# A change to a kernel

A Trainium2 kernel in Tile. Each change is traced through the code before it is run; then its result is given, and at the end why.

## The kernel

This version passes the check below.

~~~python
from collections import defaultdict
from contextlib import ExitStack
import concourse.bass as bass
import concourse.tile as tile
from concourse import mybir
from concourse.masks import make_identity
from concourse._compat import with_exitstack
F32 = mybir.dt.float32
I32 = mybir.dt.int32
AF = mybir.ActivationFunctionType
ALU = mybir.AluOpType
AX = mybir.AxisListType
PSUM = bass.MemoryType.PSUM
DRAM = bass.MemoryType.DRAM
@with_exitstack
def kernel_body(
    ctx: ExitStack,
    tc: tile.TileContext,
    x: bass.AP,
    src: bass.AP,
    mask: bass.AP,
    wqT: bass.AP,
    bq: bass.AP,
    wkT: bass.AP,
    bk: bass.AP,
    wvT: bass.AP,
    bv: bass.AP,
    lut: bass.AP,
    gate_idxT: bass.AP,
    up_idxT: bass.AP,
    down_idxT: bass.AP,
    out: bass.AP,
):
    nc = tc.nc
    P = 128
    B, C, T = x.shape
    HEADS, D = 16, 16
    LUT = lut.shape[0]
    INTER = gate_idxT.shape[1]
    NEG = 1.0e6
    EPS = 1e-5
    QK = 0.25
    NCH = T // P
    NCC = C // P
    NK = B * NCC
    NU = 2 * NK
    NH = T // P
    NO = (INTER + P - 1) // P
    AHEAD = 7
    NSTEP = NCH * NU
    PIECE = INTER // 4
    FIRST = 3
    ctx.enter_context(tc.manual_schedule())
    cpool = ctx.enter_context(tc.tile_pool(name="const", bufs=1))
    wpool = ctx.enter_context(tc.tile_pool(name="ffnw", bufs=1))
    rpool = ctx.enter_context(tc.tile_pool(name="res", bufs=2))
    xpool = ctx.enter_context(tc.tile_pool(name="xT", bufs=3))
    dpool = ctx.enter_context(tc.tile_pool(name="dram", bufs=1, space=DRAM))
    ps_a = ctx.enter_context(tc.tile_pool(name="ps_a", bufs=2, space=PSUM))
    ps_b = ctx.enter_context(tc.tile_pool(name="ps_b", bufs=4, space=PSUM))
    ident = cpool.tile([P, P], F32, tag="ident", name="ident")
    make_identity(nc, ident)
    eps = cpool.tile([P, 1], F32, tag="eps", name="eps")
    nc.vector.memset(eps, EPS)
    lut_b = cpool.tile([P, LUT], F32, tag="lut", name="lut_b")
    lut_x = cpool.tile([P, LUT // 2], I32, tag="lutx", name="lut_x")
    wg = wpool.tile([P, NH, INTER], F32, tag="wg", name="wg")
    wu = wpool.tile([P, NH, INTER], F32, tag="wu", name="wu")
    mcomp = cpool.tile([P, B, 32], F32, tag="mcomp", name="mcomp")
    x2_d = [dpool.tile([P, T], F32, tag=f"x2_{k}", name=f"x2_{k}") for k in range(NK)]
    def row_stats(pool, mv, xt, name):
        st = pool.tile([P, 6], F32, tag="bn", name=f"bn_{name}")
        nc.vector.bn_stats(st, xt)
        nc.vector.bn_aggr(mv, st)
    def row_rstd(mv, rstd, nmr):
        nc.scalar.activation(rstd, mv[:, :, 1], AF.Sqrt, bias=eps)
        nc.vector.reciprocal(rstd, rstd)
        nc.vector.scalar_tensor_tensor(nmr, mv[:, :, 0], -1.0, rstd, ALU.mult, ALU.mult)
    lut_i = lut_b.bitcast(I32)
    def look_up(pool, dst, it, name):
        rows, n = it.shape
        v = nc.vector
        def new(tag):
            return pool.tile([P, PIECE], I32, tag=tag, name=f"{tag}_{name}")[:rows, :n]
        m, ops = [], []
        def low():
            m.append(new("b0"))
            v.tensor_scalar(m[0], it, 31, 31, ALU.logical_shift_left, ALU.arith_shift_right)
        def bit(i):
            m.append(new(f"b{i}"))
            v.tensor_scalar(m[i], it, 1 << i, None, ALU.bitwise_and)
        ops.append(low)
        for i in range(1, 4):
            ops.append(lambda i=i: bit(i))
        d = dst.bitcast(I32)
        got = {}
        def leaf(k, to):
            a, c = lut_x[:rows, k : k + 1], lut_i[:rows, 2 * k : 2 * k + 1]
            v.tensor_scalar(to, m[0], a, c, ALU.bitwise_and, ALU.bitwise_xor)
            got[k] = to
        def join(level, k, k2):
            v.copy_predicated(got[k], m[level], got[k2])
        ops.append(lambda: leaf(0, d))
        ops.append(lambda: leaf(1, new("ta")))
        ops.append(lambda: join(1, 0, 1))
        ops.append(lambda: leaf(2, new("tb")))
        ops.append(lambda: leaf(3, new("ta")))
        ops.append(lambda: join(1, 2, 3))
        ops.append(lambda: join(2, 0, 2))
        ops.append(lambda: leaf(4, new("tb")))
        ops.append(lambda: leaf(5, new("ta")))
        ops.append(lambda: join(1, 4, 5))
        ops.append(lambda: leaf(6, new("tc")))
        ops.append(lambda: leaf(7, new("ta")))
        ops.append(lambda: join(1, 6, 7))
        ops.append(lambda: join(2, 4, 6))
        ops.append(lambda: join(3, 0, 4))
        return ops
    xTs = {}
    mvs = cpool.tile([P, NK, 2], F32, tag="mvs", name="mvs")
    rstds = cpool.tile([P, NK], F32, tag="rstds", name="rstds")
    nmrs = cpool.tile([P, NK], F32, tag="nmrs", name="nmrs")
    x2s, xns = {}, {}
    x3pool = []
    def load_x2(k):
        x2s[k] = rpool.tile([P, T], F32, tag="x2", name=f"x2t_{k}", bufs=4)
        nc.sync.dma_start(x2s[k], x2_d[k])
        return x2s[k]
    def stats2(k):
        row_stats(rpool, mvs[:, k, :], x2s.pop(k), f"f{k}")
    def rstd2(lo, hi):
        at = slice(4 * lo, 4 * hi)
        row_rstd(mvs[:, at, :], rstds[:, at], nmrs[:, at])
    def norm2(k):
        xns[k] = rpool.tile([P, T], F32, tag="xn2", name=f"xn2_{k}", bufs=2)
        nc.vector.tensor_scalar(
            xns[k], x2s.pop(k), rstds[:, k : k + 1], nmrs[:, k : k + 1], ALU.mult, ALU.add
        )
    def turn2(k):
        n, t = divmod(k, 4)
        if t == 0:
            pool = xpool if n % 4 < FIRST else x3pool[0]
            xTs[n] = pool.tile([P, NH, 4 * P], F32, tag="xT", name=f"xT_{n}")
        if n < FIRST:
            pt = ps_b.tile([P, 512], F32, tag="b", name=f"pt_{k}")
        else:
            pt = ps_a.tile([P, 2, 512], F32, tag="a", name=f"pt_{k}")[:, 0, :]
        xn = xns.pop(k)
        for h in range(NH):
            nc.tensor.transpose(pt[:, h * P : (h + 1) * P], xn[:, h * P : (h + 1) * P], ident)
        nc.scalar.copy(xTs[n][:, :, t * P : (t + 1) * P], pt.rearrange("p (h r) -> p h r", r=P))
    with ExitStack() as att:
        ac = att.enter_context(tc.tile_pool(name="att_const", bufs=1))
        p1 = att.enter_context(tc.tile_pool(name="att1", bufs=1))
        p2 = att.enter_context(tc.tile_pool(name="att2", bufs=2))
        pp = att.enter_context(tc.tile_pool(name="att_p", bufs=3))
        lp = att.enter_context(tc.tile_pool(name="lookup", bufs=1))
        wq = ac.tile([P, NCC, C], F32, tag="wq", name="wq")
        wk = ac.tile([P, NCC, C], F32, tag="wk", name="wk")
        wv = ac.tile([P, NCC, C], F32, tag="wv", name="wv")
        bvb = ac.tile([P, C], F32, tag="bvb", name="bvb")
        rows = ac.tile([B * NCH + 2 * NCC, P], F32, tag="rows", name="rows")
        cols = ac.tile([P, B * NCH + 2 * NCC], F32, tag="cols", name="cols")
        bqc = cols[:, B * NCH : B * NCH + NCC]
        bkc = cols[:, B * NCH + NCC : B * NCH + 2 * NCC]
        mrows = ac.tile([P, T], F32, tag="mrows", name="mrows")
        mq16, mk16 = mrows[0:B], mrows[32 : 32 + B]
        ones = mrows[96:104]
        mv1 = ac.tile([P, NK, 2], F32, tag="mv1", name="mv1")
        rstd1 = ac.tile([P, NK], F32, tag="rstd1", name="rstd1")
        nmr1 = ac.tile([P, NK], F32, tag="nmr1", name="nmr1")
        qps = [ac.tile([P, T], F32, tag=f"qp{i}", name=f"qp{i}") for i in range(4)]
        kps = [ac.tile([P, T], F32, tag=f"kp{i}", name=f"kp{i}") for i in range(4)]
        vas = [ac.tile([P, NCH, HEADS, 32], F32, tag=f"va{i}", name=f"va{i}") for i in range(2)]
        qds = [dpool.tile([8, 32, T], F32, tag=f"qd{i}", name=f"qd{i}") for i in range(2)]
        kds = [dpool.tile([8, 32, T], F32, tag=f"kd{i}", name=f"kd{i}") for i in range(2)]
        def times(row, n):
            return row.rearrange("p (o t) -> p o t", o=1).to_broadcast([1, n, T])
        xss = {}
        def load_xs(b):
            for o in range(NCC):
                xss[b, o] = rpool.tile([P, T], F32, tag="x2", name=f"xs_{b}_{o}", bufs=4)
                nc.sync.dma_start(xss[b, o], x[b, o * P : (o + 1) * P, :])
        def stats1(b):
            for o in range(NCC):
                row_stats(p2, mv1[:, b * NCC + o, :], xss.pop((b, o)), f"a{b}_{o}")
        def rstd1_of(lo, hi):
            at = slice(lo * NCC, hi * NCC)
            row_rstd(mv1[:, at, :], rstd1[:, at], nmr1[:, at])
        inp = {}
        def load_b(b):
            xn = p2.tile([P, NCC, T], F32, tag="xn", name=f"xn_{b}")
            nc.sync.dma_start(xn, x[b].rearrange("(o p) t -> p o t", p=P))
            cx = p2.tile([P, NCC, T], F32, tag="ctx", name=f"ctx_{b}")
            nc.sync.dma_start(cx, src[b].rearrange("(o p) t -> p o t", p=P))
            mb = p2.tile([P, T], F32, tag="mb", name=f"mb_{b}")
            nc.sync.dma_start(mb, mask[b, 0].partition_broadcast(P))
            inp[b] = (cx, xn, mb)
        def norm1(b, eng):
            xn = inp[b][1]
            for o in range(NCC):
                i = b * NCC + o
                eng.tensor_scalar(
                    xn[:, o, :], xn[:, o, :], rstd1[:, i : i + 1], nmr1[:, i : i + 1],
                    ALU.mult, ALU.add,
                )
        def set_ones(i):
            t = vas[i].rearrange("p c (h e) d -> p c h e d", e=2)
            for e in range(2):
                nc.gpsimd.memset(t[:, :, :, e, 16 * (1 - e) : 16 * (2 - e)], 1.0)
        cx0 = p2.tile([P, NCC, T], F32, tag="ctx", name="ctx_0")
        xn0 = p2.tile([P, NCC, T], F32, tag="xn", name="xn_0")
        mb0 = p2.tile([P, T], F32, tag="mb", name="mb_0")
        inp[0] = (cx0, xn0, mb0)
        for o in range(NCC):
            nc.sync.dma_start(xn0[:, o, :], x[0, o * P : (o + 1) * P, :])
        nc.scalar.dma_start(wk, wkT.rearrange("(o p) n -> p o n", p=P))
        nc.scalar.dma_start(cx0, src[0].rearrange("(o p) t -> p o t", p=P))
        nc.sync.dma_start(mk16, mask[:, 0, :])
        nc.sync.dma_start(mb0, mask[0, 0].partition_broadcast(P))
        w0 = pp.tile([P, 4, NCC, P], F32, tag="pt", name="w0")
        nc.gpsimd.memset(w0, 0.0)
        nc.gpsimd.memset(ones, 1.0)
        brow = pp.tile([P, P], F32, tag="pt", name="brow")
        nc.vector.memset(brow, 0.0)
        nc.vector.memset(brow[0:64, 16:P:32], NEG / QK)
        for i in range(2):
            nc.vector.memset(brow[64:P, 16 + i : P : 32], 1.0)
        mbk = pp.tile([P, T], F32, tag="pt", name="mbk")
        nc.sync.dma_start(mbk, mask[0, 0].partition_broadcast(P))
        nc.sync.dma_start(wq, wqT.rearrange("(o p) n -> p o n", p=P))
        for i, w in enumerate((bq, bk)):
            for e in range(2):
                at = 64 * i + 32 * e
                nc.gpsimd.dma_start(
                    brow[at : at + 1].rearrange("o (j e d) -> o j e d", e=2, d=D)[:, :, 0],
                    w[0:P].rearrange("(o j e d) -> o j e d", o=1, e=2, d=D)[:, :, e],
                )
        n = B * NCH
        nc.gpsimd.dma_start(rows[0:n], mask.rearrange("b o (c p) -> (b o c) p", p=P))
        for i, w in enumerate((bq, bk)):
            at = n + NCC * i
            nc.gpsimd.dma_start(rows[at : at + NCC], w.rearrange("(o p) -> o p", p=P))
        nc.gpsimd.dma_start(mq16, mask[:, 0, :])
        nc.scalar.dma_start(wv, wvT.rearrange("(o p) n -> p o n", p=P))
        nc.scalar.dma_start(bvb, bv.partition_broadcast(P))
        nc.scalar.dma_start(lut_b, lut.partition_broadcast(P))
        zeros = rpool.tile([P, T], F32, tag="rb", name="zeros", bufs=1)
        nc.gpsimd.memset(zeros, 0.0)
        def fill_rows():
            for i in (1, 0):
                nc.gpsimd.dma_start(kds[i][:, 18:32, :], zeros[0 : 8 * 14])
                nc.gpsimd.dma_start(qds[i][:, 17:32, :], zeros[0 : 8 * 15])
                nc.gpsimd.dma_start(kds[i][:, 17, :], ones)
        def load_mcomp():
            for h in range(8):
                nc.gpsimd.dma_start(
                    mcomp[16 * h : 16 * (h + 1)],
                    mask[:, 0, :].rearrange("b (a f) -> a b f", f=32),
                )
        def pad(i, e):
            w = (wk, wq)[i]
            to = w0[:, 2 * i + e].rearrange("p o (j r) -> p o j r", r=32)[:, :, :, 0:16]
            of = w[:, :, 0:P].rearrange("p o (j e d) -> p o j e d", e=2, d=D)[:, :, :, e]
            if i == 0:
                nc.vector.tensor_copy(to, of)
            else:
                nc.vector.tensor_scalar(to, of, QK, None, ALU.mult)
        def first_tile(which, e):
            i, to, m = (0, kps[e], mbk) if which == "k" else (1, qps[e], mb0)
            ps = ps_b.tile([P, 512], F32, tag="b", name=f"p{which}_first{e}")
            for o in range(NCC):
                nc.tensor.matmul(
                    ps, w0[:, 2 * i + e, o, :], inp[0][i][:, o, :],
                    start=(o == 0), stop=(o == NCC - 1),
                )
            at = 64 * (1 - i) + 32 * e
            nc.vector.scalar_tensor_tensor(to, ps, bcol[:, at : at + 1], m, ALU.add, ALU.mult)
        def warm(n):
            for _ in range(n):
                ps = ps_b.tile([P, 512], F32, tag="b", name="warm")
                nc.tensor.transpose(ps[:, :P], ident, ident)
        warm(60)
        nc.vector.tensor_scalar(mk16, mk16, -1.0, None, ALU.add)
        nc.sync.dma_start(mbk[16:P:32, :], times(mk16[0:1], 4))
        nc.sync.dma_start(mbk[17:P:32, :], ones[0:4])
        for o in range(NCC):
            row_stats(p2, mv1[:, o, :], xn0[:, o, :], f"a0_{o}")
        pad(0, 0)
        rstd1_of(0, 1)
        norm1(0, nc.vector)
        pad(1, 0)
        pc = ps_b.tile([P, 512], F32, tag="b", name="pbrow")
        nc.tensor.transpose(pc[:, :P], brow, ident)
        bcol = pp.tile([P, P], F32, tag="pt", name="bcol")
        nc.vector.tensor_copy(bcol[:, 64:P], pc[:, 64:P])
        nc.vector.tensor_scalar(bcol[:, 0:64], pc[:, 0:64], QK, None, ALU.mult)
        first_tile("k", 0)
        first_tile("q", 0)
        pc = ps_b.tile([P, 512], F32, tag="b", name="pcols")
        n += 2 * NCC
        nc.tensor.transpose(pc[:, :n], rows[:n], ident[:n, :n])
        nc.vector.tensor_copy(cols, pc[:, :n])
        nc.vector.tensor_scalar(bqc, bqc, QK, None, ALU.mult)
        nc.vector.tensor_scalar(mq16, mq16, NEG, None, ALU.mult)
        def lut_diff():
            pairs = lut_i.rearrange("p (k two) -> p two k", two=2)
            nc.vector.tensor_tensor(lut_x, pairs[:, 0], pairs[:, 1], ALU.bitwise_xor)
        nat = {}
        def project(k, which):
            b, oc = divmod(k, NCC)
            cx, xn, mb = inp[b]
            w, src_t = (wk, cx) if which == "k" else (wq, xn)
            ps = ps_b.tile([P, 512], F32, tag="b", name=f"p{which}_{k}")
            for o in range(NCC):
                nc.tensor.matmul(
                    ps, w[:, o, oc * P : (oc + 1) * P], src_t[:, o, :],
                    start=(o == 0), stop=(o == NCC - 1),
                )
            t = p1.tile([P, T], F32, tag=f"nat{which}", name=f"nat{which}_{k}")
            if which == "k":
                nc.scalar.activation(t, ps, AF.Identity, bias=bkc[:, oc : oc + 1])
            else:
                nc.scalar.activation(t, ps, AF.Identity, bias=bqc[:, oc : oc + 1], scale=QK)
            nc.gpsimd.tensor_tensor(t, t, mb, ALU.mult)
            nat[which, k] = t
        def send(k, which):
            b = k // NCC
            d, m16 = (kds, mk16) if which == "k" else (qds, mq16)
            nc.sync.dma_start(d[k % 2][:, 16, :], times(m16[b : b + 1], 8))
            nc.sync.dma_start(d[k % 2][:, 0:16, :], nat.pop((which, k)))
        def fetch(k, e):
            i = 2 * (k % 2) + e
            for d, tiles in ((kds, kps), (qds, qps)):
                nc.sync.dma_start(tiles[i], d[k % 2].rearrange("(j e) r t -> e j r t", e=2)[e])
        def project_v(k, i):
            b, half = divmod(k, 2)
            cx = inp[b][0]
            c = 2 * half + i
            ps = ps_b.tile([P, 512], F32, tag="b", name=f"pv_{b}_{c}")
            for o in range(NCC):
                nc.tensor.matmul(
                    ps[:, :C], cx[:, o, c * P : (c + 1) * P], wv[:, o, :],
                    start=(o == 0), stop=(o == NCC - 1),
                )
            vt = p2.tile([P, C], F32, tag="vt", name=f"vt_{b}_{c}")
            nc.scalar.copy(vt, ps[:, :C])
            nc.gpsimd.tensor_tensor(vt, vt, bvb, ALU.add)
            v4 = vt.rearrange("p (h e d) -> p e h d", e=2, d=D)
            a4 = vas[b % 2][:, c].rearrange("p (h e) d -> p e h d", e=2)
            m = cols[:, b * NCH + c : b * NCH + c + 1]
            for e in range(2):
                nc.gpsimd.tensor_scalar(
                    a4[:, e, :, 16 * e : 16 * e + 16], v4[:, e], m, None, ALU.mult
                )
        nms, pts, us = {}, {}, {}
        def scores(sa, sb):
            ua, ca = divmod(sa, NCH) if sa is not None else (None, None)
            ub, cb = divmod(sb, NCH) if sb is not None else (None, None)
            if ca == 0:
                nms[ua] = p2.tile([P, 4, NCH], F32, tag="nm", name=f"nm_{ua}")
            if sb is not None:
                pts[sb] = pp.tile([P, 4, T], F32, tag="pt", name=f"pt_{ub}_{cb}")
            pairs = []
            for half in range(2):
                pa = None
                pbs = {}
                if sa is not None:
                    pa = ps_a.tile([P, 2, 512], F32, tag="a", name=f"pa_{ua}_{ca}_{half}")
                for jj in range(2):
                    if sa is not None:
                        j = 2 * half + jj
                        at = slice(32 * j, 32 * j + 32)
                        nc.tensor.matmul(
                            pa[:, jj, :], qps[ua % 4][at, ca * P : (ca + 1) * P],
                            kps[ua % 4][at, :], start=True, stop=True,
                        )
                    if sb is not None:
                        j = 2 * (1 - half) + jj
                        at = slice(32 * j, 32 * j + 32)
                        pb = ps_b.tile([P, 512], F32, tag="b", name=f"pb_{ub}_{cb}_{j}")
                        nc.tensor.matmul(
                            pb, kps[ub % 4][at, cb * P : (cb + 1) * P],
                            qps[ub % 4][at, :], start=True, stop=True,
                        )
                        pbs[j] = pb
                pairs.append((half, pa, pbs))
            for half, pa, pbs in pairs:
                if pa is not None:
                    nc.vector.tensor_reduce(
                        nms[ua][:, 2 * half : 2 * half + 2, ca], pa, AX.X, ALU.max, negate=True
                    )
                for j, pb in pbs.items():
                    nc.scalar.activation(pts[sb][:, j, :], pb, AF.Exp)
        def turn_max(u):
            ps = ps_b.tile([P, 512], F32, tag="b", name=f"pmx_{u}")
            nm = nms.pop(u).rearrange("p j c -> p (j c)")
            nc.tensor.transpose(ps[: 4 * NCH, :P], nm, ident)
            mx = p2.tile([4 * NCH, P], F32, tag="mx", name=f"mx_{u}")
            nc.vector.tensor_copy(mx, ps[: 4 * NCH, :P])
            nc.gpsimd.dma_start(qps[u % 4][17 : P : 32, :].rearrange("j (c t) -> j c t", t=P), mx)
        def apply_v(u, half):
            k, e = divmod(u, 2)
            b, oc = divmod(k, NCC)
            ps = ps_b.tile([P, 512], F32, tag="b", name=f"pv_{u}_{half}")
            for i in range(2):
                c = 2 * half + i
                pt = pts.pop(NCH * u + c)
                for j in range(4):
                    nc.tensor.matmul(
                        ps[32 * j : 32 * j + 32, :], vas[b % 2][:, c, 8 * oc + 2 * j + e, :],
                        pt[:, j, :], start=(i == 0), stop=(i == 1),
                    )
            us[u, half] = rpool.tile([P, T], F32, tag=f"us{half}", name=f"us_{u}_{half}", bufs=5 - 4 * half)
            nc.scalar.copy(us[u, half], ps)
        dens, rbs = {}, {}
        def add_halves(u):
            a, b = us[u, 0], us.pop((u, 1))
            nc.gpsimd.tensor_tensor(a, a, b, ALU.add)
        def take_sums(k, e):
            if e == 0:
                dens[k] = rpool.tile([P, 32], F32, tag="den", name=f"den_{k}")
            s = us[2 * k + e, 0][16 * (1 - e) : P : 32, :]
            nc.sync.dma_start(
                dens[k][64 * e : 64 * e + 64, :], s.rearrange("j (a f) -> j a f", f=32)
            )
        def merge(k):
            a, b = us[2 * k, 0], us.pop((2 * k + 1, 0))
            for j in range(4):
                at = slice(32 * j + 16, 32 * j + 32)
                nc.sync.dma_start(a[at, :], b[at, :])
        def invert(k):
            d = dens[k]
            nc.vector.reciprocal(d, d)
            nc.vector.tensor_tensor(d, d, mcomp[:, k // NCC, :], ALU.mult)
        def send_sums(k):
            d = dens.pop(k)
            rd = dpool.tile([8, T], F32, tag=f"rd{k % 2}", name=f"rd_{k}")
            for e in range(2):
                nc.sync.dma_start(
                    rd.rearrange("(j e) t -> e j t", e=2)[e], d[64 * e : 64 * e + 64, :]
                )
            rbs[k] = rd
        def spread_sums(k):
            rb = rpool.tile([P, T], F32, tag="rb", name=f"rb_{k}", bufs=1)
            nc.sync.dma_start(
                rb, rbs[k].rearrange("h (o t) -> h o t", o=1).to_broadcast([8, 16, T])
            )
            b, oc = divmod(k, NCC)
            xr = rpool.tile([P, T], F32, tag="xr", name=f"xr_{k}", bufs=1)
            nc.sync.dma_start(xr, x[b, oc * P : (oc + 1) * P, :])
            rbs[k] = (rb, xr)
        def finish_rows(k):
            rb, xr = rbs.pop(k)
            u = us.pop((2 * k, 0))
            nc.gpsimd.tensor_tensor(rb, u, rb, ALU.mult)
            nc.gpsimd.tensor_tensor(xr, xr, rb, ALU.add)
            nc.sync.dma_start(x2_d[k], xr)
        lumps, after = defaultdict(list), defaultdict(list)
        for u in range(NU):
            lumps[4 * u + 2].append(lambda u=u: apply_v(u, 0))
            lumps[4 * u + 4].append(lambda u=u: apply_v(u, 1))
            after[4 * u + 5].append(lambda u=u: add_halves(u))
        lumps[-7].append(lambda: project(1, "k"))
        lumps[-6].append(lambda: project(1, "q"))
        after[-7].append(lambda: (pad(0, 1), pad(1, 1)))
        lumps[-5].append(lambda: first_tile("k", 1))
        lumps[-4].append(lambda: first_tile("q", 1))
        after[-6].append(lambda: send(1, "k"))
        after[-5].append(lambda: send(1, "q"))
        after[-2].append(lambda: fetch(1, 0))
        lumps[-1].append(lambda: project(2, "k"))
        lumps[0].append(lambda: project(2, "q"))
        after[1] += [lambda: send(2, "k"), lambda: send(2, "q")]
        for k in range(1, NK):
            t = 8 * k
            if k > 2:
                lumps[t - 21].append(lambda k=k: project(k, "q"))
                lumps[t - 17].append(lambda k=k: project(k, "k"))
                after[t - 19].append(lambda k=k: send(k, "q"))
                after[t - 15].append(lambda k=k: send(k, "k"))
            if k > 1:
                after[t - 12].append(lambda k=k: fetch(k, 0))
            after[t - 8].append(lambda k=k: fetch(k, 1))
        for k in range(NK):
            t = 8 * k
            after[t + 7].append(lambda k=k: take_sums(k, 0))
            after[t + 11].append(lambda k=k: (take_sums(k, 1), merge(k)))
            after[t + 13].append(lambda k=k: invert(k))
            after[t + 14].append(lambda k=k: send_sums(k))
            after[t + 17].append(lambda k=k: spread_sums(k))
            after[t + 19].append(lambda k=k: finish_rows(k))
        for u in range(NU):
            lumps[4 * u - 3].append(lambda u=u: turn_max(u))
        lumps[-3].append(lambda: project_v(0, 0))
        lumps[-2] += [lambda: project_v(0, 1), lambda: project_v(1, 0)]
        lumps[-1].append(lambda: project_v(1, 1))
        for k in range(2, NK):
            for i in range(2):
                lumps[8 * k - 15 + 4 * i].append(lambda k=k, i=i: project_v(k, i))
        for b in range(2, B):
            after[16 * b - 31].append(lambda b=b: load_b(b))
            after[16 * b - 25].append(lambda b=b: norm1(b, nc.gpsimd))
        stats_at = {1: -2, 2: 1, 3: 2, 4: 4, 5: 5}
        for b in range(6, B):
            stats_at[b] = 3 * (b - 6) + 9
        for b in range(1, B):
            if b > 2:
                after[stats_at[b] - 3].append(lambda b=b: load_xs(b))
            after[stats_at[b]].append(lambda b=b: stats1(b))
        for lo, hi in ((1, 2), (2, 6), (6, B)):
            after[stats_at[hi - 1] + (lo > 1)].append(lambda lo=lo, hi=hi: rstd1_of(lo, hi))
        after[-8] += [fill_rows, lambda: (load_xs(1), load_b(1), load_piece(lp, 0))]
        after[-7].append(lambda: set_ones(0))
        after[-4].append(lambda: set_ones(1))
        after[-2].append(lambda: norm1(1, nc.gpsimd))
        after[-2].append(lambda: load_xs(2))
        after[2].append(load_mcomp)
        after[-1].append(lut_diff)
        pieces = [
            (w, idx, h, k)
            for k in range(4)
            for w, idx in ((wg, gate_idxT), (wu, up_idxT))
            for h in range(NH)
        ]
        EARLY = 22
        its = {}
        def load_piece(pool, i):
            w, idx, h, k = pieces[i]
            it = pool.tile([P, PIECE], I32, tag="idx", name=f"idx_{i}", bufs=2)
            nc.sync.dma_start(it, idx[h * P : (h + 1) * P, k * PIECE : (k + 1) * PIECE])
            its[i] = it
        def lookups(pool, lo, hi):
            if lo not in its:
                load_piece(pool, lo)
            for i in range(lo, hi):
                w, idx, h, k = pieces[i]
                ops = look_up(pool, w[:, h, k * PIECE : (k + 1) * PIECE], its.pop(i), f"{i}")
                if i + 1 < hi:
                    load_piece(pool, i + 1)
                for op in ops:
                    op()
                    yield
        early = lookups(lp, 0, EARLY)
        busy = {s for s in stats_at.values()} | {4 * u - 3 for u in range(NU)}
        NT = 4 * FIRST
        turns = NSTEP - 2 * NT
        for i in range(16):
            after[turns - 9 - 3 * (16 - i)].append(lambda i=i: load_x2(i))
            after[turns - 5 - 3 * (16 - i)].append(lambda i=i: stats2(i))
            busy.add(turns - 5 - 3 * (16 - i))
        for i in range(NT):
            after[turns - 3 + 2 * i].append(lambda i=i: load_x2(i))
            after[turns + 2 * i].append(lambda i=i: norm2(i))
            lumps[turns + 1 + 2 * i].append(lambda i=i: turn2(i))
        after[turns - 6].append(lambda: rstd2(0, 4))
        for i in range(2):
            after[NSTEP - 3 + 2 * i].append(lambda i=i: load_x2(NT + i))
        for s in range(min(min(after), min(lumps)), NSTEP + 2):
            sa = s + AHEAD if 0 <= s + AHEAD < NSTEP else None
            sb = s if 0 <= s < NSTEP else None
            if sa is not None or sb is not None:
                scores(sa, sb)
            for fn in lumps.pop(s, ()):
                fn()
            for fn in after.pop(s, ()):
                fn()
            if s >= 0:
                n = 0 if s in stats_at.values() else 1 if s in busy or s > turns - 54 else 2
                for _ in range(n + (3 if sa is None else 0)):
                    next(early, None)
        for _ in early:
            pass
        for s in sorted(lumps):
            for fn in lumps[s]:
                fn()
        last = []
        for s in sorted(after):
            last += after[s]
    with ExitStack() as ffn:
        wd_pool = ffn.enter_context(tc.tile_pool(name="wd", bufs=1))
        xep = ffn.enter_context(tc.tile_pool(name="xe", bufs=2))
        x3pool.append(ffn.enter_context(tc.tile_pool(name="xT3", bufs=1)))
        first = ffn.enter_context(ExitStack())
        sp = first.enter_context(tc.tile_pool(name="ffns", bufs=1))
        lp = first.enter_context(tc.tile_pool(name="lookup2", bufs=1))
        f1 = first.enter_context(tc.tile_pool(name="ffn1", bufs=4))
        wd = wd_pool.tile([P, NO, T], F32, tag="wd", name="wd")
        sw = sp.tile([P, 3, 2, INTER], F32, tag="sw", name="sw")
        nblocks = NK // 4
        hds = [dpool.tile([NO, P, 4 * P], F32, tag=f"h{n}", name=f"h_{n}") for n in range(nblocks)]
        v = nc.vector
        def rows_of(o):
            return min(P, INTER - o * P)
        def store_h(n, o, ht, rows):
            nc.sync.dma_start(hds[n][o, :rows, :], ht[:rows])
        a11, a12 = wg[:, 0:2], wg[:, 2:4]
        a21, a22 = wu[:, 0:2], wu[:, 2:4]
        def combine_w(lo, hi):
            at = slice(lo, hi)
            s1, s2, s4 = (sw[:, i, :, at] for i in range(3))
            yield v.tensor_tensor(s1, a21[:, :, at], a22[:, :, at], ALU.add)
            yield v.tensor_tensor(s2, s1, a11[:, :, at], ALU.subtract)
            yield v.tensor_tensor(a21[:, :, at], a11[:, :, at], a21[:, :, at], ALU.subtract)
            yield v.tensor_tensor(s4, a12[:, :, at], s2, ALU.subtract)
        xes = {}
        def combine_x(p):
            x1, x2 = xTs[2 * p], xTs[2 * p + 1]
            b11, b21, b12, b22 = x1[:, 0:2], x1[:, 2:4], x2[:, 0:2], x2[:, 2:4]
            xe = xes[p] = xep.tile([P, 3, 2, 4 * P], F32, tag="xe", name=f"xe_{p}")
            yield v.tensor_tensor(xe[:, 0], b22, b12, ALU.subtract)
            yield v.tensor_tensor(b12, b12, b11, ALU.subtract)
            yield v.tensor_tensor(xe[:, 1], b22, b12, ALU.subtract)
            yield v.tensor_tensor(xe[:, 2], b21, xe[:, 1], ALU.subtract)
        def lookups_d():
            half = T // 2
            for o in range(NO):
                rows = rows_of(o)
                for i in range(2):
                    at = slice(i * half, (i + 1) * half)
                    it = lp.tile([P, PIECE], I32, tag="idx", name=f"idx_d{o}_{i}", bufs=2)
                    it = it[:rows, :half]
                    nc.sync.dma_start(it, down_idxT[o * P : o * P + rows, at])
                    for op in look_up(lp, wd[:rows, o, at], it, f"d{o}_{i}"):
                        op()
                        yield
        def between():
            yield from combine_w(P, 3 * P)
            yield from combine_w(3 * P, 5 * P)
            yield from lookups(lp, EARLY, 24)
            yield from combine_w(5 * P, 8 * P)
            ready.add(5)
            yield from lookups(lp, 24, len(pieces))
            yield from combine_w(8 * P, INTER)
            ready.add(8)
            yield from combine_w(0, P)
            yield from lookups_d()
        ready = set()
        todo = between()
        def fill(n):
            for _ in range(n):
                next(todo, None)
        def gate_up(n, o):
            rows = rows_of(o)
            at = slice(o * P, o * P + rows)
            ps = ps_a.tile([P, 2, 512], F32, tag="a", name=f"pgu_{n}_{o}")
            for i, w in enumerate((wg, wu)):
                for h in range(NH):
                    nc.tensor.matmul(
                        ps[:rows, i, :], w[:, h, at], xTs[n][:, h, :],
                        start=(h == 0), stop=(h == NH - 1),
                    )
            sg = rpool.tile([P, 4 * P], F32, tag="us0", name=f"sg_{n}_{o}", bufs=5)
            nc.scalar.activation(sg[:rows], ps[:rows, 0, :], AF.Silu)
            ht = f1.tile([P, 4 * P], F32, tag="ht", name=f"ht_{n}_{o}")
            v.tensor_tensor(ht[:rows], sg[:rows], ps[:rows, 1, :], ALU.mult)
            store_h(n, o, ht, rows)
        def unit(p, o, hooks):
            rows = rows_of(o)
            at = slice(o * P, o * P + rows)
            x1, x2, xe = xTs[2 * p], xTs[2 * p + 1], xes[p]
            b11, b21, b22, t1 = x1[:, 0:2], x1[:, 2:4], x2[:, 2:4], x2[:, 0:2]
            def product(i, a, b):
                ps = ps_b.tile([P, 512], F32, tag="b", name=f"p{i}_{p}_{o}")[:rows]
                for h in range(2):
                    nc.tensor.matmul(ps, a[:, h, at], b[:, h, :], start=h == 0, stop=h == 1)
                return ps
            def add(to, ps, other):
                v.tensor_tensor(to, ps, other, ALU.add)
            p1 = rpool.tile([P, 4 * P], F32, tag="us1", name=f"p1_{p}_{o}", bufs=1)[:rows]
            nc.scalar.copy(p1, product(1, a11, b11))
            w = rpool.tile([P, 4 * P], F32, tag="us0", name=f"w_{p}_{o}", bufs=5)[:rows]
            add(w, product(6, sw[:, 1], xe[:, 1]), p1)
            hooks[0]()
            fill(2)
            sg = rpool.tile([P, 4 * P], F32, tag="rb", name=f"sg_{p}_{o}", bufs=1)[:rows]
            add(sg, product(2, a12, b21), p1)
            nc.scalar.activation(sg, sg, AF.Silu)
            fill(3)
            r = rpool.tile([P, 4 * P], F32, tag="us0", name=f"r_{p}_{o}", bufs=5)[:rows]
            add(r, product(7, a21, xe[:, 0]), w)
            hooks[1]()
            fill(2)
            p5 = product(5, sw[:, 0], t1)
            add(w, p5, w)
            hb = f1.tile([P, 4 * P], F32, tag="ht", name=f"hb_{p}_{o}")[:rows]
            add(hb, p5, r)
            fill(2)
            ha = f1.tile([P, 4 * P], F32, tag="ht", name=f"ha_{p}_{o}")[:rows]
            add(ha, product(4, a22, xe[:, 2]), r)
            nc.gpsimd.tensor_tensor(ha, ha, sg, ALU.mult)
            store_h(2 * p, o, ha, rows)
            hooks[2]()
            fill(2)
            add(w, product(3, sw[:, 2], b22), w)
            nc.scalar.activation(w, w, AF.Silu)
            nc.gpsimd.tensor_tensor(hb, hb, w, ALU.mult)
            store_h(2 * p + 1, o, hb, rows)
            fill(3)
        order = [(p, o) for o in range(1, 8) for p in range(2)]
        order += [(p, o) for p in range(2) for o in range(8, NO)]
        order += [(p, o) for p in range(2, 4) for o in range(NO)]
        hooks = defaultdict(list)
        def turn_blocks(n, at):
            k = 4 * n
            def step(i):
                if i:
                    turn2(k + i - 1)
                if i < 8:
                    norm2(k + i)
                if i + 3 < 8:
                    load_x2(k + i + 3)
                if i == 8:
                    for _ in combine_x(n // 2):
                        pass
            for i in range(3):
                hooks[at - 1, 2].append(lambda i=i: load_x2(k + i))
            for i in range(9):
                hooks[at + i // 3, i % 3].append(lambda i=i: step(i))
        turn_blocks(4, order.index((1, 8)))
        turn_blocks(6, order.index((2, 2)))
        for i in range(8):
            k = 4 * 4 + 2 * i
            hooks[i, 0].append(lambda k=k: (load_x2(k), load_x2(k + 1)))
            hooks[i + 1, 0].insert(0, lambda k=k: (stats2(k), stats2(k + 1)))
        hooks[9, 1].append(lambda: rstd2(4, nblocks))
        norm2(4 * FIRST)
        norm2(4 * FIRST + 1)
        load_x2(4 * FIRST + 2)
        load_x2(4 * FIRST + 3)
        gate_up(0, 0)
        for fn in last:
            fn()
        turn2(4 * FIRST)
        turn2(4 * FIRST + 1)
        norm2(4 * FIRST + 2)
        norm2(4 * FIRST + 3)
        gate_up(1, 0)
        turn2(4 * FIRST + 2)
        turn2(4 * FIRST + 3)
        for _ in combine_x(0):
            pass
        fill(8)
        gate_up(2, 0)
        fill(10)
        gate_up(3, 0)
        for _ in combine_x(1):
            pass
        fill(2)
        def run(fns):
            for fn in fns:
                fn()
        hs = {}
        for i, (p, o) in enumerate(order):
            if p < 2 and o in (5, 8):
                while o not in ready:
                    fill(1)
            if (p, o) == (3, 2):
                parts = [xpool.tile([P, NH, 4 * P], F32, tag="xT", name=f"h0_{j}") for j in range(2)]
                parts.append(xep.tile([P, 3, 2, 4 * P], F32, tag="xe", name="h0_2")
                             .rearrange("p a b t -> p (a b) t"))
                hs[0] = []
                for j, part in enumerate(parts):
                    for q in range(4 * j, min(4 * j + 4, NO)):
                        hs[0].append(part[:, q - 4 * j, :])
                for j, part in enumerate(parts[:2]):
                    nc.sync.dma_start(part, hds[0][4 * j : 4 * j + 4].rearrange("o p t -> p o t"))
                nc.sync.dma_start(parts[2][:, 0:2], hds[0][8:10].rearrange("o p t -> p o t"))
                rows = rows_of(NO - 1)
                nc.sync.dma_start(parts[2][:rows, 2, :], hds[0][NO - 1, :rows, :])
            unit(p, o, [lambda i=i, j=j: run(hooks.pop((i, j), ())) for j in range(3)])
        for _ in todo:
            pass
        first.close()
        hp = ffn.enter_context(tc.tile_pool(name="ffnh", bufs=2))
        def load_h(n):
            h = hp.tile([P, NO, 4 * P], F32, tag="h", name=f"h_{n}")
            rows = rows_of(NO - 1)
            nc.sync.dma_start(h[:, 0 : NO - 1, :], hds[n][0 : NO - 1].rearrange("o p t -> p o t"))
            nc.sync.dma_start(h[:rows, NO - 1, :], hds[n][NO - 1, :rows, :])
            hs[n] = [h[:, o, :] for o in range(NO)]
        def down(n):
            xrs = [load_x2(4 * n + t) for t in range(4)]
            if n + 1 < nblocks:
                load_h(n + 1)
            for t in range(4):
                po = ps_b.tile([P, 512], F32, tag="b", name=f"po_{n}_{t}")
                for o in range(NO):
                    rows = rows_of(o)
                    nc.tensor.matmul(
                        po, hs[n][o][:rows, t * P : (t + 1) * P], wd[:rows, o, :],
                        start=(o == 0), stop=(o == NO - 1),
                    )
                ob = rpool.tile([P, T], F32, tag=("rb", "xr")[t % 2], name=f"ob_{n}_{t}", bufs=1)
                v.tensor_tensor(ob, po, xrs[t], ALU.add)
                b, o = divmod(4 * n + t, NCC)
                nc.sync.dma_start(out[b, o * P : (o + 1) * P, :], ob)
            hs.pop(n)
        for n in range(nblocks):
            down(n)
_INS = [
    ("x", False),
    ("ctx_2048", False),
    ("mask_Bx1x2048_fk1", False),
    ("L0_xattn_Wq", True),
    ("L0_xattn_bq", False),
    ("L0_xattn_Wk", True),
    ("L0_xattn_bk", False),
    ("L0_xattn_Wv", True),
    ("L0_xattn_bv", False),
    ("L0_ffn_lut", False),
    ("L0_ffn_gate_idx", True),
    ("L0_ffn_up_idx", True),
    ("L0_ffn_down_idx", True),
]
_OUTS = [((16, 256, 512), "float32")]
def kernel(**inputs):
    import numpy as _np
    import concourse.bacc as _bacc
    import concourse.tile as _tile
    from concourse import mybir as _mybir
    from concourse.bass_utils import run_bass_kernel_spmd as _run
    nc = _bacc.Bacc("TRN2", target_bir_lowering=False, num_devices=1)
    arrays, args = {}, []
    for name, turned in _INS:
        a = _np.asarray(inputs[name])
        a = _np.ascontiguousarray(a.T if turned else a)
        arrays[f"in_{name}_dram"] = a
        args.append(
            nc.dram_tensor(
                f"in_{name}_dram", a.shape, _mybir.dt.from_np(a.dtype), kind="ExternalInput"
            ).ap()
        )
    for i, (shape, dtype) in enumerate(_OUTS):
        dt = _mybir.dt.from_np(_np.dtype(dtype))
        args.append(nc.dram_tensor(f"out_{i}_dram", shape, dt, kind="ExternalOutput").ap())
    with _tile.TileContext(nc) as tc:
        kernel_body(tc, *args)
    r = _run(nc, [arrays], core_ids=[0])
    return r.results[0]["out_0_dram"]
~~~

## The check

Each version is built for the chip and then run in the instruction-level simulator with its race detector on. The run must end, and the outputs must be finite and agree with the reference within bounds. A version can fail by a data race, a semaphore race, a deadlock, NaN or inf, wrong values, a read of memory that it has not written, or a refusal by the build. The simulator fills memory that was never written with NaN and refuses most reads of bytes that still belong to an earlier tile. Tile gives a tile its slot at its first write; tiles of one tag take their slots in the order in which the code first writes them, while other ready work may be reordered; a deadlock over slots is found when the kernel is built.

## Change 1, to the kernel above

~~~diff
--- before.py
+++ after.py
@@ -566,7 +566,7 @@
             for fn in after.pop(s, ()):
                 fn()
             if s >= 0:
-                n = 0 if s in stats_at.values() else 1 if s in busy or s > turns - 54 else 2
+                n = 0 if s in stats_at.values() else 1 if s in busy or s > turns - 10 else 2
                 for _ in range(n + (3 if sa is None else 0)):
                     next(early, None)
         for _ in early:
@@ -614,16 +614,21 @@
             yield v.tensor_tensor(xe[:, 2], b21, xe[:, 1], ALU.subtract)
         def lookups_d():
             half = T // 2
-            for o in range(NO):
-                rows = rows_of(o)
-                for i in range(2):
-                    at = slice(i * half, (i + 1) * half)
-                    it = lp.tile([P, PIECE], I32, tag="idx", name=f"idx_d{o}_{i}", bufs=2)
-                    it = it[:rows, :half]
-                    nc.sync.dma_start(it, down_idxT[o * P : o * P + rows, at])
-                    for op in look_up(lp, wd[:rows, o, at], it, f"d{o}_{i}"):
-                        op()
-                        yield
+            parts = [(o, slice(i * half, (i + 1) * half)) for o in range(NO) for i in range(2)]
+            ids = {}
+            def load(j):
+                if j < len(parts):
+                    o, at = parts[j]
+                    it = lp.tile([P, PIECE], I32, tag="idx", name=f"idx_d{j}", bufs=2)
+                    ids[j] = it[: rows_of(o), :half]
+                    nc.sync.dma_start(ids[j], down_idxT[o * P : o * P + rows_of(o), at])
+            load(0)
+            for j, (o, at) in enumerate(parts):
+                ops = look_up(lp, wd[: rows_of(o), o, at], ids.pop(j), f"d{j}")
+                load(j + 1)
+                for op in ops:
+                    op()
+                    yield
         def between():
             yield from combine_w(P, 3 * P)
             yield from combine_w(3 * P, 5 * P)
@@ -718,35 +723,38 @@
             for i in range(9):
                 hooks[at + i // 3, i % 3].append(lambda i=i: step(i))
         turn_blocks(4, order.index((1, 8)))
-        turn_blocks(6, order.index((2, 2)))
+        turn_blocks(6, order.index((2, 5)))
         for i in range(8):
-            k = 4 * 4 + 2 * i
-            hooks[i, 0].append(lambda k=k: (load_x2(k), load_x2(k + 1)))
-            hooks[i + 1, 0].insert(0, lambda k=k: (stats2(k), stats2(k + 1)))
-        hooks[9, 1].append(lambda: rstd2(4, nblocks))
-        norm2(4 * FIRST)
-        norm2(4 * FIRST + 1)
-        load_x2(4 * FIRST + 2)
-        load_x2(4 * FIRST + 3)
+            for n, at in ((4, 8), (6, 15)):
+                hooks[at + i, 0].append(lambda k=4 * n + i: load_x2(k))
+                hooks[at + i, 1].append(lambda k=4 * n + i: stats2(k))
+        for n, at in ((4, 16), (6, 23)):
+            hooks[at, 0].append(lambda n=n: rstd2(n, n + 2))
+        k = 4 * FIRST
+        norm2(k)
+        norm2(k + 1)
+        for fn in last[:2]:
+            fn()
+        load_x2(k + 2)
+        load_x2(k + 3)
         gate_up(0, 0)
-        for fn in last:
+        gate_up(1, 0)
+        turn2(k)
+        turn2(k + 1)
+        norm2(k + 2)
+        norm2(k + 3)
+        for fn in last[2:]:
             fn()
-        turn2(4 * FIRST)
-        turn2(4 * FIRST + 1)
-        norm2(4 * FIRST + 2)
-        norm2(4 * FIRST + 3)
-        gate_up(1, 0)
-        turn2(4 * FIRST + 2)
-        turn2(4 * FIRST + 3)
         for _ in combine_x(0):
             pass
-        fill(8)
         gate_up(2, 0)
+        turn2(k + 2)
+        turn2(k + 3)
         fill(10)
         gate_up(3, 0)
         for _ in combine_x(1):
             pass
-        fill(2)
+        fill(6)
         def run(fns):
             for fn in fns:
                 fn()
@@ -778,11 +786,43 @@
             rows = rows_of(NO - 1)
             nc.sync.dma_start(h[:, 0 : NO - 1, :], hds[n][0 : NO - 1].rearrange("o p t -> p o t"))
             nc.sync.dma_start(h[:rows, NO - 1, :], hds[n][NO - 1, :rows, :])
-            hs[n] = [h[:, o, :] for o in range(NO)]
+            return h
+        HO = (NO - 1) // 2
+        last_rows = rows_of(NO - 1)
+        lo, hi = slice(0, 2 * P), slice(2 * P, 4 * P)
+        wl, wh, wz = wd[:, 0:HO], wd[:, HO : 2 * HO], wd[:last_rows, NO - 1]
+        def part_of(t, i):
+            flat = t.rearrange("p a t -> p (a t)") if len(t.shape) == 3 else t.rearrange("p a b t -> p (a b t)")
+            n = HO * 2 * P
+            return flat[:, i * n : (i + 1) * n].rearrange("p (o t) -> p o t", t=2 * P)
+        hn = {1: load_h(1), 2: load_h(2)}
+        t2 = part_of(x3pool[0].tile([P, NH, 4 * P], F32, tag="xT", name="t2"), 0)
+        t4 = hp.tile([P, HO, 2 * P], F32, tag="t4", name="t4", bufs=1)
+        s1s = [None, part_of(xpool.tile([P, NH, 4 * P], F32, tag="xT", name="s1_1"), 0)]
+        se = [None, xep.tile([P, 3, 2, 4 * P], F32, tag="xe", name="se_1")]
+        v.tensor_tensor(t2, wh[:, :, hi], wl[:, :, hi], ALU.subtract)
+        v.tensor_tensor(t2, t2, wl[:, :, lo], ALU.add)
+        v.tensor_tensor(t4, wh[:, :, lo], t2, ALU.subtract)
+        def combine_h(n):
+            h = hn[n]
+            s1, e = s1s[n % 2], se[n % 2]
+            s2, s4 = part_of(e, 0), part_of(e, 1)
+            d = e.rearrange("p a b t -> p (a b t)")[:last_rows, 2 * HO * 2 * P : (2 * HO + 1) * 2 * P]
+            a11, a21 = h[:, 0:HO, lo], h[:, 0:HO, hi]
+            a12, a22 = h[:, HO : 2 * HO, lo], h[:, HO : 2 * HO, hi]
+            yield v.tensor_tensor(s1, a21, a22, ALU.add)
+            yield v.tensor_tensor(s2, s1, a11, ALU.subtract)
+            yield v.tensor_tensor(a21, a11, a21, ALU.subtract)
+            yield v.tensor_tensor(s4, a12, s2, ALU.subtract)
+            z = h[:last_rows, NO - 1]
+            yield v.tensor_tensor(d, z[:, lo], z[:, hi], ALU.subtract)
+        def store_rows(k, ob):
+            b, o = divmod(k, NCC)
+            nc.sync.dma_start(out[b, o * P : (o + 1) * P, :], ob)
+        def new_ob(i, name):
+            return rpool.tile([P, T], F32, tag=("rb", "xr")[i], name=name, bufs=1)
         def down(n):
             xrs = [load_x2(4 * n + t) for t in range(4)]
-            if n + 1 < nblocks:
-                load_h(n + 1)
             for t in range(4):
                 po = ps_b.tile([P, 512], F32, tag="b", name=f"po_{n}_{t}")
                 for o in range(NO):
@@ -791,13 +831,61 @@
                         po, hs[n][o][:rows, t * P : (t + 1) * P], wd[:rows, o, :],
                         start=(o == 0), stop=(o == NO - 1),
                     )
-                ob = rpool.tile([P, T], F32, tag=("rb", "xr")[t % 2], name=f"ob_{n}_{t}", bufs=1)
+                ob = new_ob(t % 2, f"ob_{n}_{t}")
                 v.tensor_tensor(ob, po, xrs[t], ALU.add)
-                b, o = divmod(4 * n + t, NCC)
-                nc.sync.dma_start(out[b, o * P : (o + 1) * P, :], ob)
-            hs.pop(n)
-        for n in range(nblocks):
-            down(n)
+                store_rows(4 * n + t, ob)
+        def down7(n, t):
+            h = hn[n]
+            s1, e = s1s[n % 2], se[n % 2]
+            z, d = h[:last_rows, NO - 1], e.rearrange("p a b t -> p (a b t)")[:last_rows, 4 * HO * P :]
+            first_t, second_t = slice(t * P, (t + 1) * P), slice((t + 2) * P, (t + 3) * P)
+            xrs = [load_x2(4 * n + t), load_x2(4 * n + t + 2)]
+            def product(i, a, b, *more):
+                ps = ps_b.tile([P, 512], F32, tag="b", name=f"q{i}_{n}_{t}")[:, 0 : 2 * P]
+                for o in range(HO):
+                    nc.tensor.matmul(
+                        ps, a[:, o, first_t], b[:, o, :],
+                        start=o == 0, stop=o == HO - 1 and not more,
+                    )
+                if more:
+                    nc.tensor.matmul(ps, more[0], more[1], start=False, stop=True)
+                return ps
+            def tile_of(tag, name, bufs):
+                return rpool.tile([P, T], F32, tag=tag, name=f"{name}_{n}_{t}", bufs=bufs)[:, 0 : 2 * P]
+            def add(to, ps, other):
+                v.tensor_tensor(to, ps, other, ALU.add)
+            obs = [new_ob(i, f"ob_{n}_{t}_{i}") for i in range(2)]
+            p1 = tile_of("us1", "q1", 1)
+            nc.scalar.copy(p1, product(1, h[:, 0:HO, lo], wl[:, :, lo]))
+            add(obs[0][:, lo], product(2, h[:, HO : 2 * HO, lo], wh[:, :, lo], z[:, first_t], wz[:, lo]), p1)
+            w, r = tile_of("us0", "qw", 5), tile_of("us0", "qr", 5)
+            add(w, product(6, part_of(e, 0), t2), p1)
+            add(r, product(7, h[:, 0:HO, hi], t3), w)
+            p5 = product(5, s1, wl[:, :, hi], z[:, second_t], wz[:, hi])
+            add(w, p5, w)
+            add(obs[1][:, hi], p5, r)
+            add(obs[1][:, lo], product(4, h[:, HO : 2 * HO, hi], t4, z[:, second_t], wz[:, lo]), r)
+            add(obs[0][:, hi], product(3, part_of(e, 1), wh[:, :, hi], d[:, first_t], wz[:, hi]), w)
+            for i in (1, 0):
+                nc.gpsimd.tensor_tensor(obs[i], obs[i], xrs[i], ALU.add)
+                store_rows(4 * n + t + 2 * i, obs[i])
+        for _ in combine_h(1):
+            pass
+        down(0)
+        s1s[0] = part_of(xpool.tile([P, NH, 4 * P], F32, tag="xT", name="s1_0"), 0)
+        t3 = part_of(xpool.tile([P, NH, 4 * P], F32, tag="xT", name="t3"), 0)
+        se[0] = xep.tile([P, 3, 2, 4 * P], F32, tag="xe", name="se_0")
+        v.tensor_tensor(t3, wh[:, :, hi], wl[:, :, hi], ALU.subtract)
+        v.tensor_tensor(wl[:, :, hi], wl[:, :, hi], wl[:, :, lo], ALU.subtract)
+        for n in range(1, nblocks):
+            down7(n, 0)
+            if n + 1 < nblocks:
+                for _ in combine_h(n + 1):
+                    pass
+            down7(n, 1)
+            hn.pop(n)
+            if n + 2 < nblocks:
+                hn[n + 2] = load_h(n + 2)
 _INS = [
     ("x", False),
     ("ctx_2048", False),
~~~

### Trace

1. Hunks in order.
- H1: `s > turns - 54` becomes `s > turns - 10`; this changes the pace of `early` (pool `lookup`, `wg`, `wu`).
- H2: `lookups_d` loads `idx` (bufs=2) one part ahead.
- H3: `turn_blocks(6, ...)` moves to `order.index((2, 5))`. The `load_x2`/`stats2`/`rstd2` hooks are rewritten (tag `x2`, `mvs`, `rstds`, `nmrs`). The prologue is reordered (`last`, `turn2`, `combine_x(0)`, `gate_up`, `fill`).
- H4: `load_h` returns the tile. New `t2`, `t4`, `s1s`, `se` (tags `xT`, `xe`, `t4`, `h`), `combine_h`, `new_ob`.
- H5: `down7` (tags `b`, `us0`, `us1`, `rb`, `xr`, `x2`), `t3`, an in-place update of `wl[:, :, hi]`, and the new block loop.

2. Constants. `_OUTS` gives B=16, C=256, T=512. So NCC=2, NK=32, NU=64, NSTEP=256, NT=12, turns=232, nblocks=8. `hds[0][8:10]` followed by `NO - 1` gives NO=11 and HO=5. INTER is not printed.

3. H1. The generator yields more operations per step, in the same order. `for _ in early` drains the rest either way, so only the interleaving on the Vector queue changes.

4. H2. `look_up` only builds closures. `load(j + 1)` writes the second `idx` slot while part j waits to be read. That slot held part j-1, whose readers, the first four ops, were all traced before `load(j + 1)`. Two tiles are live in two slots. The guard `j < len(parts)` ends the chain at j=21.

5. H3, which rows get statistics. The attention phase runs `stats2(i)` for `i in range(16)` and `rstd2(0, 4)`, covering columns 0..15. The old hooks took k=16,18,...,30 with k+1, covering 16..31, and then ran `rstd2(4, nblocks)`.
The new hooks use `k=4 * n + i`, `i in range(8)`, for n=4 and n=6. n=4 gives 16..23 and n=6 gives 24..31. `rstd2(4, 6)` slices 16:24 and `rstd2(6, 8)` slices 24:32. Coverage is complete.

6. H3, timing of hooks. `order` holds 14 entries for o=1..7, then (0,8),(0,9),(0,10) at 14..16, (1,8..10) at 17..19, (2,o) at 20+o, and (3,o) at 31+o.
- `turn_blocks(4, 17)`: loads at `hooks[16, 2]`, steps at units 17..19. Stats for 16..23 run at units 8..15 and `rstd2(4, 6)` at (16,0), before the first `norm2(16)` at (17,0).
- `turn_blocks(6, 25)`: loads at (24,2), steps at 25..27. Stats for 24..31 run at units 15..22 and `rstd2(6, 8)` at (23,0), before `norm2(24)` at (25,0). `xes[3]` is made at (27,2), before unit 31.

7. H3, does the overlap at units 16..19 exhaust tag `x2` (bufs=4) or clash in `x2s`? The keys differ: 16..23 against 24..31. Within one hook list the `turn_blocks` entries come first.
- (16,0): load 25. (16,1): stats 25. (16,2): load 16,17,18, three live.
- (17,0): `norm2(16)`, load 19, then load 26, giving live {17,18,19,26}, four.
- (17,1): `norm2(17)`, load 20, `stats2(26)`, giving three. (17,2): `norm2(18)`, load 21, three.
- (18,0): `norm2(19)`, load 22, load 27, four. (18,1): `norm2(20)`, load 23, stats 27, three. (18,2): `norm2(21)`, two.
- (19,0): `norm2(22)`, load 28. The count falls from here.
The peak is four, and every load is traced after the reader that frees a slot. Slots come from the free pool, so nothing waits in a cycle.

8. H3, prologue. The main loop runs s up to 257. `last` holds the `after` entries above that: s=259 `finish_rows(30)` (8·30+19) and `take_sums(31,1)` with `merge`, then `invert`, `send_sums`, `spread_sums`, `finish_rows` for 31. `last[:2]` therefore finishes row 30 and frees `rb` and `xr`. `last[2:]` writes `x2_d[31]` long before its first load at unit 22.
`xn2` (bufs=2): `norm2(12)`, `norm2(13)`, `turn2(12)`, `turn2(13)`, `norm2(14)`, `norm2(15)`, so at most two are live. `turn2(14)` and `turn2(15)` precede `gate_up(3, 0)` and `combine_x(1)`.
`combine_x(0)` overwrites `b12` in `xTs[1]` after `gate_up(1, 0)` has read it. `gate_up(2, 0)` reads `xTs[2]`, which stays untouched.
Fills before unit (0,1) total 10+6=16. `combine_w(P, 3 * P)` needs 4. Columns 3P..5P need 8, also met. `combine_w(0, P)` overwrites `a21[:, :, 0:P]` only after `ready.add(8)`, far behind the four `gate_up` calls.

9. H4, slots and shapes. `part_of` takes n=5·256=1280 elements. An `xT` tile has 2048, so part 0 fits. An `xe` tile has 3072: parts at 0..1280 and 1280..2560, and `d` at 2560..2816. In `down7`, `4 * HO * P` = 2560 is the same start, and `first_t` reaches at most 256 columns.
`xpool` (3 slots) holds `h0_0`, `h0_1` and `xTs[6]`, whose last reader is unit 41, so `s1_1` takes that slot. `t2` follows `xTs[7]`. In `xep`, `h0_2` replaced `xe_2`, and `se_1` replaces `xe_3`. `t3` is first written after `down(0)` has read the parts; `s1_0` and `se_0` are first written in `combine_h(2)`. The end state has `s1_1`, `s1_0`, `t3` in 3 slots and `se_1`, `se_0` in 2. `load_h(n + 2)` follows `down7(n, 1)`, which releases `h_n`.
Space: `t4` adds 5120 B per partition to the 45056 B of `h`. The pools closed by `first.close()` held `ht` at 8192 B, plus `sw` at 24·INTER ≥ 30744 B, plus nine PIECE tiles at 9·INTER ≥ 11529 B. That is at least 50465 B against 50176 B, so it fits in the freed room.

10. H5, algebra. Let A11,A12,A21,A22 be the quarters of h, and B11=wl lo, B12=wl hi, B21=wh lo, B22=wh hi.
- t2=B22−B12+B11, t4=B21−t2, t3=B22−B12, T1=B12−B11. T1 is written in place after `down(0)`, `t2` and `t3` have read the original.
- S1=A21+A22, S2=S1−A11, S3=A11−A21, S4=A12−S2.
- C11=P1+P2+z1·wz lo.
- w=P1+P6, r=w+P7, p5=S1·T1+z2·wz hi.
- C22=r+p5 carries z2·wz hi, as required.
- C21=r+A22·t4+z2·wz lo. Winograd has U3−A22(T2−B21), and t4 has the opposite sign, so it agrees.
- C12=w+p5+S4·B22+d·wz hi with d=z1−z2, so the z2 term cancels to z1·wz hi.
Token index: `a[:, o, first_t]` of a `hi` quarter is block t+2, which matches `second_t`, `xrs[1]` and `store_rows(4 * n + t + 2 * i)`. Rows 4..31 are all stored, and `down(0)` stores rows 0..3.

11. H5, legality and order. Each `add` has one PSUM input; the Trainium skill, page "PSUM — Partial Sum Buffer", allows at most one. The GpSimd adds touch SBUF only. Each product opens with `start=o == 0` in its own bank, and the extra matmul accumulates onto the same 128 partitions and 256 columns. Live PSUM tiles are consumed in order, the first on Scalar and the others on Vector, within 4 slots. `us0` holds 2 of 5 slots. `p1` is last read by `add(w, ...)` before the next `q1`. `obs[0]` and `obs[1]` are written in both halves before the residual add. `combine_h(n + 1)` writes the other parity, last read in `down7(n - 1, 1)`. `load_h(1)` and `load_h(2)` read rows stored earlier.

12. Weighing. No fault is found. The riskiest new access is `load_x2(26)` at (17,0), which takes the fourth `x2` slot; `norm2(16)` and the hook order keep the count at four. The narrow SBUF margin for `t4` comes next. Winograd rounding in fp32 is expected to be small, though the bounds are not printed. The forecast is a pass.

Verdict before the run: it passes the check (chance of passing: 80 in 100).

### Result

The version passed the check. It also gave the right result on a Trainium2 chip.

## Why change 1 passed

A near version read memory that it had not written, or went out of bounds:

~~~text
RuntimeError: Attempt to read data for sbuf tensor rstds_122 (id: 14) accessed memory that's uninitialized
~~~

From that version to this one:

~~~diff
--- before.py
+++ after.py
@@ -724,5 +724,5 @@
                 hooks[at + i // 3, i % 3].append(lambda i=i: step(i))
         turn_blocks(4, order.index((1, 8)))
-        turn_blocks(6, order.index((2, 2)))
+        turn_blocks(6, order.index((2, 5)))
         for i in range(8):
             for n, at in ((4, 8), (6, 15)):
~~~

The exposed place is the order of statistics and normalisation for blocks 6 and 7 (rows 24..31). The change delays them: `stats2(k)` for k=24..31 runs at units 15..22, and `hooks[at, 0].append(lambda n=n: rstd2(n, n + 2))` with `(6, 23)` writes `rstds[:, 24:32]` at unit 23. `norm2(k)` reads `rstds[:, k : k + 1]`.

The rule comes from the code: dependencies follow the order of tracing, so `rstd2(6, 8)` must be traced before `norm2(24)`. `order` has 14 + 6 entries before p=2, so (2, o) is unit 20 + o. `turn_blocks(6, order.index((2, 5)))` puts `norm2(24)` at hook (25, 0), two units after the write.

The near version kept `order.index((2, 2))`, unit 22. There `step(0)`, `step(1)` and `step(2)` call `norm2(24)`, `norm2(25)` and `norm2(26)` one unit before `rstd2(6, 8)`. Its message reports an uninitialized read of `rstds_122`; it names no instruction, so the first reader is likely `norm2(24)` at hook (22, 0). In the original kernel `(2, 2)` was safe because `rstd2(4, nblocks)` ran at `hooks[9, 1]`. On a chip the near version would likely scale those rows by stale SBUF bytes (not run).

The trace in hindsight. Step 6 decided it: `rstd2(6, 8)` at (23,0) precedes `norm2(24)` at (25,0). Step 12 ranked the `x2` slot count as riskiest; the near version broke at the order that step 6 closed.

Step 9 is right in "plus nine PIECE tiles": pool `lookup2` holds `b0`..`b3`, `ta`, `tb`, `tc`, two `idx` slots, which is nine, so the count stands on recount, as do 50465 B and 50176 B. Step 3 is false in saying that only the interleaving on the Vector queue changes: `lookups` also calls `load_piece`, so its `nc.sync.dma_start` loads of `idx` move too. This did not affect the result.

Step 2 inferred NO=11 with INTER not printed, and the space bound of step 9 rests on it. The result settles the room for `t4` and the rounding of the seven-product scheme for these inputs.

To carry over. When a change moves the hooks that run `stats2` and `rstd2` to later units, turn every hook position into a unit number and check that each `rstd2` slice is traced before the first `norm2` that reads those columns of `rstds`.
